# A change to a kernel

A Trainium2 kernel in raw Bass. Each change is traced through the code before it is run; then its result is given, and at the end why.

## The inputs

From the reference program:

~~~python
kernel_name = 'mk_conv_preact_d2_conv_nchw128_1a9ae1'
~~~

The reference program's inputs, by name, type and shape:

~~~text
x: float32 [16, 128, 64, 64]
L0_conv_g_pos: float32 [3, 128, 128, 3, 3]
L0_conv_g_neg: float32 [3, 128, 128, 3, 3]
L0_conv_bias: float32 [128]
L0_conv_input_factor: float32 []
L0_conv_output_factor: float32 []
L1_conv_Wq: float32 [64, 128]
L1_conv_Wk: float32 [64, 128]
L1_conv_Wv: float32 [64, 128]
L1_conv_B: float32 [64, 64]
L1_conv_Wm: float32 [128, 64]
~~~

## The kernel

This version passes the check below. Parts that the changes do not touch are left out, as marked.

~~~python
from contextlib import ExitStack
import concourse.bass as bass
from concourse import mybir
ALU = mybir.AluOpType
ACT = mybir.ActivationFunctionType
F32 = mybir.dt.float32
F16 = mybir.dt.float16
I16 = mybir.dt.int16
P = 128
B, H, W = 16, 64, 64
NP = 3
IC = 64
GROUP = 4
EPS = 1e-5
ROWS = 16
NG = H // ROWS
PX = ROWS * W
# ... lines 18 to 29 left out
Z_ACT = (18, 25, 35, 41)
KV_DVE = (22, 33, 40, 46)
SUMS_DVE = (24, 35, 42, 49)
Z_POOL = (18, 25, 35, 42)
ADD_POOL = (35, 42, 49, 59)
TAIL = {"KV_PE": (20, 26, 32, 36), "SUMS_PE": (22, 28, 34, 38), "MIX_PE": (26, 32, 36, 39),
        "KV_ACT": (20, 26, 32, 36), "SUMS_ACT": (22, 28, 34, 43), "MIX_ACT": (26, 32, 36, 46), "Z_ACT": (18, 23, 29, 35),
        "KV_DVE": (21, 27, 33, 36), "SUMS_DVE": (23, 29, 35, 44), "Z_POOL": (18, 23, 29, 35), "ADD_POOL": (27, 33, 37, 48)}
X_STATS = (0, 2, 4, 6)
X_SPREAD = 9
X_GROUP = 14
X_MOMENTS = 15
COMBINE = (20, 0)
DOUBLE = (17, 35)
# ... lines 44 to 50 stand in the diff
LEVEL = (17, 19, 20, 24)
QUANTISE = (18, 20, 21, 25)
SQUARE = (19, 21, 24, 26)
CUBIC = (20, 22, 27, 33)
TRANSFORM = (26, 29, 3, 11)
HIGH = (30, 32, 6, 14)
LAST_ORDER = (("keys_values", 0), ("keys_values", 1), ("sums", 0), ("keys_values", 2), ("sums", 1),
              ("keys_values", 3), ("queries", 0), ("sums", 2), ("queries", 1), ("sums", 3), ("queries", 2),
              ("mix", 0), ("queries", 3), ("mix", 1), ("mix", 2), ("mix", 3))
LEVELS = 127.0
C = 0.6 / LEVELS
ALPHA = 0.1 * C * C
WSCALE = 64.0
STEP = 2.0 ** -8
# ... lines 65 to 69 left out
def conv_layers_kernel(nc, x, g_pos, g_neg, bias, in_factor, out_factor, Wq, Wk, Wv, Bm, Wm, out):
# ... lines 71 to 75 left out
    with ctx:
        def sb(name, shape, dt=F32):
            return ctx.enter_context(nc.sbuf_tensor(name, shape, dt))
        def sem(name):
            return ctx.enter_context(nc.semaphore(name))
        xr = [sb(f"xr{i}", [P, H * W]) for i in range(RING)]
        f = sb("f", [P, H + 2, W])
        T = sb("T", [P, 2, 3, H // 4, 2, W], F16)
        shared = sb("shared", [P, NP * 4 * 3 * P + 4 * 3 * P])
        y2 = [shared[:, k * PX:(k + 1) * PX] for k in range(2)]
        pieces = [shared[:, 4 * PX + k * HALF:4 * PX + (k + 1) * HALF] for k in range(4)]
        t32 = sb("t32", [P, 3, TILES, 2, W])
        WH = sb("WH", [P, NP, 3, PRODUCTS, P], F16)
        WL = sb("WL", [P, NP, 3, PRODUCTS, P], F16)
        q16 = [sb(f"q16{i}", [P, PX], I16) for i in range(2)]
        m2 = sb("m2", [P, 2, HALF])
        duo = sb("duo", [P, 3, HALF])
        duo_flat = duo[:, :, :].rearrange("p a n -> p (a n)")
        delta = duo_flat[:, 0:PX].rearrange("p (t k c) -> p t k c", k=4, c=W)
        ab = duo_flat[:, PX:PX + HALF].rearrange("p (t e c) -> p t e c", e=2, c=W)
        uall = sb("uall", [P, NP, HPX], I16)
        u = [uall[:, i, :] for i in range(NP)]
        junk = sb("junk", [P, PX], F16)
        zf = pieces[3]
        q32 = pieces[3]
        z32 = sb("z32", [P, PX])
        last_t = T[:, :, :, :, :, :].rearrange("p a b c d e -> p (a b c d e)")
        last_f = f[:, :, :].rearrange("p r w -> p (r w)").bitcast(F16)
        def work(name, dt, size):
            first = sb(name, [P, size], dt) if dt == F16 else pieces[("ek", "ekv", "rec").index(name)]
            half_words = size * (2 if dt == F32 else 1)
            out = [first[:, :] if dt == F16 else first]
            src, at = (last_f, free_f) if name == "rec" else (last_t, free_t)
            for k in range(1, NG):
                piece = src[:, at[0]:at[0] + half_words]
                out.append(piece.bitcast(F32) if dt == F32 else piece)
                at[0] += half_words
            return out
        free_t, free_f = [0], [0]
        zh = work("zh", F16, PX)
        zl = work("zl", F16, PX)
        ek = work("ek", F32, HALF)
        ekv = work("ekv", F32, HALF)
        rec = work("rec", F32, HALF)
        def two(name, shape):
# ... lines 121 to 126 stand in the diff
        hst = sb("hst", [P, NG, 6])
        hmv = sb("hmv", [P, 2])
        hch = sb("hch", [P, 1])
        gin = two("gin", [P, GROUP + 1])
        gst = two("gst", [P, 6])
        gmv = two("gmv", [P, 2])
        gv = two("gv", [P, 1])
        rs = two("rs", [P, 1])
        sc1 = sb("sc1", [P, 1])
        bi1 = sb("bi1", [P, 1])
        bi2 = sb("bi2", [P, 1])
        wqkv = [sb(f"wqkv{i}", [P, 3 * IC], F16) for i in range(2)]
        eb2 = sb("eb2", [P, P])
        wmf = sb("wmf", [P, P])
        ident = sb("ident", [P, P])
        gsum = sb("gsum", [P, P])
        mask = sb("mask", [P, GROUP])
        mask_made = sem("mask_made")
        mhalf = sb("mhalf", [P, 1])
        bcol = sb("bcol", [P, 1])
        inf = sb("inf", [P, 1])
        outf = sb("outf", [P, 1])
        fin = sb("fin", [P, 1])
# ... lines 150 to 154 left out
        eye4 = sb("eye4", [P, P])
        wqk_in, wv_in, bm_in, wm_in = (xr[3][:, NP * CK + n * P:NP * CK + (n + 1) * P] for n in range(4))
        A = [ctx.enter_context(nc.psum_tensor(f"A{i}", [P, 2, HALF], F32)) for i in range(2)]
        low_pair = ctx.enter_context(nc.psum_tensor("B", [P, 2, HALF], F32))
# ... lines 159 to 202 left out
        biased = sem("biased")
        first_done = sem("first_done")
        tail_part = sem("tail_part")
        tail_stats = sem("tail_stats")
        tail_moments = sem("tail_moments")
        leveled = sem("leveled")
        quantised = sem("quantised")
        squared = sem("squared")
        f_ready = sem("f_ready")
        delta_made = sem("delta_made")
        ab_made = sem("ab_made")
        t_ready = sem("t_ready")
        th_ready = sem("th_ready")
        tl_ready = sem("tl_ready")
# ... lines 217 to 222 stand in the diff
        grouped = [sem("grouped0"), sem("grouped1")]
        gstats = [sem("gstats0"), sem("gstats1")]
        gmean = [sem("gmean0"), sem("gmean1")]
        gvar = [sem("gvar0"), sem("gvar1")]
        pool_step = [sem("pool_step0"), sem("pool_step1")]
        scale_made = sem("scale_made")
        scale_ready = sem("scale_ready")
        z_scale = sem("z_scale")
        zf_ready = sem("zf_ready")
        z_made = sem("z_made")
        zl_ready = sem("zl_ready")
        zh_ready = sem("zh_ready")
        last_zf = sem("last_zf")
        last_zl = sem("last_zl")
# ... lines 237 to 253 left out
        def waits_apart(eng, *waits):
            values = [v if isinstance(v, int) else eng.to_reg(v) for _, v in waits]
            eng.wait_ge(consts_made, 1)
            for (s, _), v in zip(waits, values):
                eng.wait_ge(s, v)
# ... lines 259 to 270 left out
        def nth(image, per_image, m, back=0):
            return image * per_image + (m + 1 - back * per_image)
# ... lines 273 to 275 left out
        def second(name, p, slot, images):
            prev2, prev = images[:2]
            last = B - 1 if isinstance(p, int) and p >= B - 1 else None
            if prev2:
                table = TAIL if last and p - 2 == B - 2 else STEADY
# ... lines 281 to 283 left out
            if prev and (images[2] or not last):
                table = TAIL if last and p - 1 == B - 2 else STEADY
# ... lines 286 to 289 left out
        def phases(eng, phase):
# ... lines 291 to 294 left out
            with eng.Fori(2 + RING, B - 5, RING) as p:
                for k in range(RING):
                    phase(p + k, (2 + k) % RING, (True, True, True, True))
            phase(B - 2, (B - 2) % RING, (True, True, True, True))
            phase(B - 1, (B - 1) % RING, (True, True, True, False))
            phase(B, B % RING, (True, True, False, False))
        @block.sync
        def _(sp):
# ... lines 303 to 306 left out
            def store(image, m, k):
                if isinstance(image, int) and image == B - 1:
# ... lines 309 to 334 left out
            for g in range(NG):
                sp.wait_ge(stats_in[0], g + 1)
                load(1, 1, g)
            def phase(p, m, images):
                prev2, prev, cur, nxt = images
# ... lines 340 to 342 left out
                if isinstance(p, int) and p == 0:
                    sp.wait_ge(w_turned, 9)
                    sp.wait_ge(sums_made, NP)
                if isinstance(p, int) and p == 1:
                    sp.wait_ge(w_diff, NP)
                    sp.wait_ge(small_turned, 1)
                if nxt and not (isinstance(p, int) and p + 2 >= B):
                    for g in range(NG):
                        sp.wait_ge(stats_in[0], nth(p + 1, NG, g))
# ... lines 352 to 354 left out
                if prev and cur:
# ... lines 356 to 360 left out
            for k in range(NG):
                sp.wait_ge(stored[k], 16 * B)
        @block.tensor
        def _(pe):
# ... lines 365 to 384 left out
            def taps(bank, plane, parity, h, j, fresh):
                pair, e = PLACE[j]
                tiles = slice(2 * h * TILES, 2 * (h + 1) * TILES)
                out = bank.rearrange("p (t w) -> p t w", w=W)
                for y, lo, hi in ((1, 0, W), (0, 1, W), (2, 0, W - 1)):
# ... lines 390 to 396 left out
            def others_read(p, slots, images):
                prev2, prev, cur, nxt = images
                for slot in slots:
                    if slot == X_GROUP and nxt:
                        pe.wait_ge(gvar[0], nth(p + 1, 1, 0))
                    if slot == X1_GROUP and prev:
# ... lines 403 to 412 left out
            def middle(p, parity, n, j, images):
                prev2, prev, cur, nxt = images
                h, i = divmod(n, NP)
                if j == 2:
# ... lines 417 to 419 left out
                    if not prev and h == 0:
                        pe.wait_ge(w_done, 3 * (i + 1))
                    if prev or n:
# ... lines 423 to 425 left out
                    elif prev:
                        earlier = (not (isinstance(p, int) and p <= 2), prev2, True, True)
                        others_read(p - 1, range(SLOTS - 6, SLOTS), earlier)
                if j == 1 and (prev or n >= 2):
# ... lines 430 to 443 left out
            def group_stats(which, image):
                pe.wait_ge(spread[which], nth(image, 1, 0))
                nc.tensor.matmul(low_pair[:, which, 0:GROUP + 1], gsum[:, :], gin[which][:, :],
# ... lines 447 to 459 left out
            def keys_values(image, k, w):
                pe.wait_ge(zh_ready, nth(image, NG, k))
                if isinstance(image, int) and image == 0 and k == 0:
                    pe.wait_ge(small_done, 1)
                if w:
                    pe.wait_ge(rounded, STEPS * B)
                project(banks[w][0], 1, w, (0, 1))
                project(banks[w][1], 2, w, (0, 1))
                if isinstance(image, int) and image == B - 1 and k % 2 == 0:
                    pe.wait_ge(last_zl, k // 2 + 1)
                elif isinstance(image, int) and image == B - 1:
# ... lines 471 to 475 left out
            def numerator_denominator(image, k, w):
                waits_apart(pe, (ekv_ready, nth(image, NG, k)))
# ... lines 478 to 525 left out
            def phase(p, m, images):
                prev2, prev, cur, nxt = images
                for slot in range(SLOTS):
# ... lines 529 to 531 left out
                    if place >= 4 and n == 0 and prev and cur:
# ... lines 533 to 538 left out
                    if not prev and slot in (2, 3, 4, 8, 9, 10):
                        turn_weights(1 + slot // 6, place - 2)
                    if not prev and slot == 13:
                        turn_small()
                    if slot == X_GROUP and nxt:
# ... lines 544 to 546 left out
                    if slot == X1_GROUP and prev:
# ... lines 548 to 571 left out
        def _(act):
# ... lines 573 to 577 left out
            def small_weights():
                act.wait_ge(small_turned, 1)
                nc.scalar.activation(wqkv[0][:, :], L[0][:, 0:3 * IC], ACT.Identity, scale=WSCALE)
                nc.scalar.activation(wmf[:, :], L[1][:, P:2 * P], ACT.Identity, scale=WSCALE).then_inc(small_high, 1)
# ... lines 582 to 585 left out
            def level(image, m, q):
# ... lines 587 to 589 left out
                if not (isinstance(image, int) and image == 0 and q < 2):
                    act.wait_ge(f_ready, nth(image, NG, q - 2))
                nc.scalar.activation(q16[b][:, :], xr[m][:, q * PX:(q + 1) * PX], ACT.Identity,
                                     bias=bi1[:, :], scale=sc1[:, :]).then_inc(leveled, 1)
            def cubic(image, q):
                b = q % 2
                act.wait_ge(quantised, nth(image, NG, q))
                if not (isinstance(image, int) and image == 0):
                    act.wait_ge(t_ready, nth(image, NG, min(q + 1, NG - 1), 1))
                nc.scalar.activation(f_rows(q), integers(q), ACT.Square, scale=ROOT
                                     ).then_inc(squared, 1)
            def rows_high(image, parity, g):
                act.wait_ge(t_ready, nth(image, NG, g))
                if not (isinstance(image, int) and image == 0):
# ... lines 604 to 607 left out
            def head_stats_x(q):
                act.wait_ge(loaded[q], 16)
                if q == 0:
                    nc.scalar.activation(shift[0][:, :], xr[0][:, 0:1], ACT.Identity, scale=-1.0).then_inc(shifted[0], 1)
                    act.wait_ge(shifted[0], 1)
                else:
                    act.wait_ge(stats_in[0], q)
                for k, func in enumerate((ACT.Identity, ACT.Square)):
                    if k:
                        act.wait_ge(passed[0], q + 2)
                    nc.scalar.activation(junk[:, :], xr[0][:, q * PX:(q + 1) * PX], func, bias=shift[0][:, :],
                                         accum_out=moments[0][:, k, q:q + 1]
                                         ).then_inc(stats_in[0] if k else passed[0], 2)
            def first_scaled():
                d = tap_weights(0)
                act.wait_ge(w_diff, 1)
                for k in range(2):
                    nc.scalar.activation(parts[:, k], d[:, 1 + k], ACT.Identity, scale=-CSCALE / 6
                                         ).then_inc(first_parts, 1)
            def channel_stats(which, src, image, q, before):
                if q == 0:
                    if not (isinstance(image, int) and image == 0):
                        act.wait_ge(spread[which], nth(image, 1, 0, 1))
                    nc.scalar.activation(shift[which][:, :], src[:, 0:1], ACT.Identity, scale=-1.0
                                         ).then_inc(shifted[which], 1)
                    act.wait_ge(shifted[which], nth(image, 1, 0))
                if before:
                    act.wait_ge(stats_in[before[0]], nth(before[1], NG, before[2]))
                for k, func in enumerate((ACT.Identity, ACT.Square)):
                    if k:
                        act.wait_ge(passed[which], nth(image, NG, q))
                    nc.scalar.activation(junk[:, :], src[:, q * PX:(q + 1) * PX], func, bias=shift[which][:, :],
                                         accum_out=moments[which][:, k, q:q + 1]
                                         ).then_inc(stats_in[which] if k else passed[which], 1)
# ... lines 642 to 647 left out
            def last_stats(m):
                act.wait_ge(tail_part, 3)
                act.wait_ge(stats_in[1], nth(B - 1, NG, 1))
                for k, func in enumerate((ACT.Identity, ACT.Square)):
                    if k:
                        act.wait_ge(passed[1], nth(B - 1, NG, 3))
                    nc.scalar.activation(junk[:, :], xr[m][:, 2 * PX:3 * PX], func, bias=shift[1][:, :],
                                         accum_out=moments[1][:, k, 2:3]).then_inc(stats_in[1] if k else passed[1], 2)
# ... lines 656 to 660 left out
            def adc_round(p, n, first):
# ... lines 662 to 665 left out
                nc.scalar.copy(u[i].rearrange("p (t k c) -> p k t c", k=4, c=W)[:, 0:4:3],
                               A[n % 2][:, :, :].rearrange("p e (t w) -> p e t w", w=W)).then_inc(rounded, 1)
            def double(p, h):
                act.wait_ge(rounded, nth(p, STEPS, NP * h))
                act.wait_ge(inner_made, nth(p, STEPS, NP * h))
                nc.scalar.activation(u[0], u[0], ACT.Identity, scale=2.0).then_inc(doubled, 1)
            def add_bias(p, m, h):
                xh = xr[m][:, h * HPX:(h + 1) * HPX]
                nc.scalar.activation(xh, xh, ACT.Identity, bias=bcol[:, :]).then_inc(biased, 1)
            def z_high(image, m, k, w):
                if k == 0:
                    act.wait_ge(z_scale, nth(image, 1, 0))
                nc.scalar.activation(zh[w], xr[m][:, k * PX:(k + 1) * PX], ACT.Identity,
                                     bias=bi2[:, :], scale=rs[1][:, :]).then_inc(zh_ready, 1)
            def z_split(image, m, k):
                if k == 0:
                    act.wait_ge(z_scale, nth(image, 1, 0))
                if k or not (isinstance(image, int) and image == 0):
                    act.wait_ge(zl_ready, nth(image, 2 * NG, 2 * k - 1))
                nc.scalar.activation(z32[:, :], xr[m][:, k * PX:(k + 1) * PX], ACT.Identity,
                                     bias=bi2[:, :], scale=rs[1][:, :]).then_inc(z_made, 1)
                act.wait_ge(z_made, nth(image, NG, k))
                if k or not (isinstance(image, int) and image == 0):
                    act.wait_ge(q_ready, nth(image, NG, k - 1))
                nc.scalar.copy(zh[0], z32[:, :]).then_inc(zh_ready, 1)
            def exponent(image, k, w):
                act.wait_ge(kv_ready, nth(image, NG, k))
                nc.scalar.activation(ek[w], banks[w][0], ACT.Exp, scale=1.0 / WSCALE).then_inc(exp_ready, 1)
            def guess(image, k, w):
# ... lines 695 to 697 left out
                nc.scalar.activation(rec[w], ek[w], ACT.Exp, scale=-1.0).then_inc(guess_ready, 1)
# ... lines 699 to 701 left out
            def evict(image, k):
                act.wait_ge(mix_ready, nth(image, NG, k))
                if k >= 2 or not (isinstance(image, int) and image == 0):
                    act.wait_ge(y_added[k % 2], nth(image, 32, 16 * (k // 2) - 1))
                nc.scalar.activation(y2[k % 2].rearrange("p (r c n) -> p c r n", r=2, n=QUART),
                                     low_pair[:, :, :].rearrange("p c (r n) -> p c r n", r=2), ACT.Identity,
                                     scale=1.0 / WSCALE).then_inc(evicted, 1)
# ... lines 709 to 722 left out
            def phase(p, m, images):
                prev2, prev, cur, nxt = images
                first = not prev
                before, two_before, after = (m + 3) % RING, (m + 2) % RING, (m + 1) % RING
                for slot in range(SLOTS):
# ... lines 728 to 732 left out
                    if place == 0 and n < 2 and prev and cur:
# ... lines 734 to 745 left out
                    if nxt and slot in X_STATS:
                        q = X_STATS.index(slot)
                        stats_x(p + 1, after, q, (0, p + 1, q - 1) if q else (1, p - 1, 1) if prev else (0, p, 3))
                    if not cur and slot == X1_STATS[2]:
                        last_stats(before)
                    if prev and cur and slot in X1_STATS[2:]:
                        q = X1_STATS.index(slot)
                        stats_x1(p - 1, before, q,
                                 (1, p - 1, 2) if q == 3 else (0, p + 1, 3) if nxt else (1, p - 1, 1))
                    if cur and slot in X1_STATS[:2]:
                        q = X1_STATS.index(slot)
                        stats_x1(p, m, q, (1, p, 0) if q else (1, p - 1, 3) if prev else (0, p + 1, 3))
# ... lines 758 to 763 left out
                    if nxt and slot in LEVEL:
                        level(p + 1, after, LEVEL.index(slot))
                    if nxt and slot in SQUARE:
                        cubic(p + 1, SQUARE.index(slot))
                    if nxt and slot in HIGH[:2]:
                        rows_high(p + 1, 1 - m % 2, HIGH.index(slot))
                if not cur and prev:
                    z_high(p - 1, before, 0, 0)
                    z_high(p - 1, before, 1, 1)
                    for k in range(NG):
                        exponent(p - 1, k, k)
                        if k < NG - 2:
                            z_high(p - 1, before, k + 2, k + 2)
                        if k:
                            guess(p - 1, k - 1, k - 1)
                    guess(p - 1, NG - 1, NG - 1)
            nc.scalar.preload_act_table_set("natural_log_exp_and_others")
# ... lines 781 to 786 stand in the diff
            level(0, 0, 0)
            level(0, 0, 1)
            cubic(0, 0)
            cubic(0, 1)
            level(0, 0, 2)
            cubic(0, 2)
            high_weights(0)
            rows_high(0, 0, 0)
            rows_high(0, 0, 1)
            phases(act, phase)
        @block.vector
        def _(dve):
            def weight_sums(i):
                d = tap_weights(i)
# ... lines 801 to 811 left out
                stt(out=left, in0=d[:, 0], scalar=-CSCALE / 6, in1=right, op0=ALU.mult, op1=ALU.add
                    ).then_inc(parts_made, 1)
                stt(out=far, in0=d[:, 0], scalar=CSCALE / 24, in1=right, op0=ALU.mult, op1=ALU.subtract
                    ).then_inc(parts_made, 1)
                dve.wait_ge(parts_made, made + 3)
                nc.vector.tensor_tensor(U[:, i, 0], left, half, ALU.add)
                nc.vector.tensor_tensor(U[:, i, 1], left, half, ALU.subtract)
# ... lines 819 to 821 left out
                stt(out=U[:, i, 2], in0=half, scalar=-0.5, in1=far, op0=ALU.mult, op1=ALU.add)
                stt(out=U[:, i, 3], in0=half, scalar=0.5, in1=far, op0=ALU.mult, op1=ALU.add
                    ).then_inc(sums_made, 1)
            def low_weights(i, y):
                n = 3 * i + y
                dve.wait_ge(w_high, n + 1)
                nc.vector.scalar_tensor_tensor(out=WL[:, i, y, :, :].rearrange("p j o -> p (j o)"),
                                               in0=turned(n), scalar=1.0,
                                               in1=WH[:, i, y, :, :].rearrange("p j o -> p (j o)"),
                                               op0=ALU.mult, op1=ALU.subtract).then_inc(w_done, 1)
            def small_low():
# ... lines 833 to 835 left out
                nc.vector.scalar_tensor_tensor(out=wqkv[1][:, :], in0=L[0][:, 0:3 * IC], scalar=WSCALE,
                                               in1=wqkv[0][:, :], op0=ALU.mult, op1=ALU.subtract
                                               ).then_inc(small_done, 1)
            def head_sums():
                count = 2.0 * PX
                nc.vector.memset(moments[0][:, :, 3], 0.0).then_inc(head_moments, 1)
                for i, q in enumerate((1, 3)):
                    dve.wait_ge(loaded[q], 16)
                    for h in range(2):
                        at = q * PX + h * HALF
                        nc.vector.bn_stats(hst[:, 2 * i + h, :], xr[0][:, at:at + HALF]).then_inc(head_stats, 1)
                dve.wait_ge(head_stats, NG)
                nc.vector.bn_aggr(hmv[:, :], hst[:, :, :].rearrange("p a b -> p (a b)")).then_inc(head_stats, 1)
                dve.wait_ge(head_stats, NG + 1)
                dve.wait_ge(shifted[0], 1)
                nc.vector.tensor_scalar(hch[:, :], hmv[:, 0:1], shift[0][:, :], None, ALU.add).then_inc(head_stats, 1)
                dve.wait_ge(head_stats, NG + 2)
                nc.vector.tensor_scalar(moments[0][:, 0, 1:2], hch[:, :], count, None, ALU.mult).then_inc(head_moments, 1)
                nc.vector.scalar_tensor_tensor(out=hmv[:, 0:1], in0=hch[:, :], scalar=hch[:, :], in1=hmv[:, 1:2],
                                               op0=ALU.mult, op1=ALU.add).then_inc(head_stats, 1)
# ... lines 856 to 879 stand in the diff
                nc.vector.bn_stats(gst[which][:, :], sums[:, 0:GROUP]).then_inc(gstats[which], 1)
                waits_apart(dve, (gstats[which], nth(image, 1, 0)))
                nc.vector.bn_aggr(gmv[which][:, :], gst[which][:, :]).then_inc(gmean[which], 1)
                dve.wait_ge(gmean[which], nth(image, 1, 0))
                nc.vector.tensor_scalar(gv[which][:, :], sums[:, GROUP:GROUP + 1], -1.0 / (GROUP * H * W),
                                        gmv[which][:, 1:2], ALU.mult, ALU.add).then_inc(gvar[which], 1)
            def quantise(image, q):
                dve.wait_ge(leveled, nth(image, NG, q))
                nc.vector.tensor_scalar(integers(q), q16[q % 2][:, :], LEVELS, -LEVELS, ALU.min, ALU.max
                                        ).then_inc(quantised, 1)
            def cubic_f(image, q):
                dve.wait_ge(squared, nth(image, NG, q))
                nc.vector.scalar_tensor_tensor(out=f_rows(q), in0=f_rows(q), scalar=KAPPA, in1=integers(q),
                                               op0=ALU.add, op1=ALU.mult).then_inc(f_ready, 1)
            def mixed(p, slot):
# ... lines 895 to 897 left out
                return () if isinstance(p, int) and p == 0 else (p - 1, STEPS - 1)
            def transform(image, g, mixed):
                dve.wait_ge(f_ready, nth(image, NG, min(g + 1, NG - 1)))
                if not (isinstance(image, int) and image == 0 and g == 0):
# ... lines 902 to 906 left out
                flat = duo_flat[:, 0:PX].rearrange("p (k w) -> p k w", w=W)
                nc.vector.tensor_tensor(flat, f[:, at + 2:at + 2 + ROWS, :], f[:, at:at + ROWS, :], ALU.subtract
                                        ).then_inc(delta_made, 1)
                mid = f[:, at + 1:at + 1 + ROWS, :].rearrange("p (t r) w -> p t (r w)", r=4)
                nc.vector.scalar_tensor_tensor(out=ab.rearrange("p t e w -> p t (e w)"),
                                               in0=mid[:, :, 0:2 * W], scalar=-4.0, in1=mid[:, :, 2 * W:4 * W],
                                               op0=ALU.mult, op1=ALU.add).then_inc(ab_made, 1)
                dve.wait_ge(delta_made, nth(image, NG, g))
                nc.vector.scalar_tensor_tensor(out=t32[:, 0].rearrange("p t e w -> p t (e w)"),
                                               in0=delta[:, :, 0:2].rearrange("p t e w -> p t (e w)"), scalar=-4.0,
                                               in1=delta[:, :, 2:4].rearrange("p t e w -> p t (e w)"),
                                               op0=ALU.mult, op1=ALU.add)
                for e, c in ((0, 2.0), (1, -2.0)):
                    nc.vector.scalar_tensor_tensor(out=t32[:, 1, :, e, :], in0=delta[:, :, 1], scalar=c,
                                                   in1=delta[:, :, 2], op0=ALU.mult, op1=ALU.add)
                dve.wait_ge(ab_made, nth(image, NG, g))
                nc.vector.tensor_tensor(t32[:, 2, :, 0, :], ab[:, :, 1, :], ab[:, :, 0, :], ALU.add)
                nc.vector.tensor_tensor(t32[:, 2, :, 1, :], ab[:, :, 1, :], ab[:, :, 0, :], ALU.subtract
                                        ).then_inc(t_ready, 1)
            def head_rows_low(g):
                for pair in range(3):
# ... lines 928 to 930 left out
                    last = nc.vector.tensor_tensor(low, t32[:, pair, :, :, :].rearrange("p t e w -> p (t e w)"),
                                                   high, ALU.subtract)
                last.then_inc(tl_ready, 1)
            def mix_middle(p, n, images):
                prev2, prev, cur, nxt = images
                h, i = divmod(n, NP)
                bank = A[n % 2]
                rows = u[i].rearrange("p (t k c) -> p t k c", k=4, c=W)
                minus, plus = duo[:, 0, :], duo[:, 1, :]
                def tiles(t):
                    return t.rearrange("p (t w) -> p t w", w=W)
# ... lines 942 to 945 left out
                elif prev:
                    dve.wait_ge(mid_mixed, nth(p - 1, STEPS, STEPS - 1))
                for g, slot in enumerate(TRANSFORM):
                    if n * 6 - 2 < slot <= n * 6 + 4 and (nxt or g > 1):
                        dve.wait_ge(t_ready, nth(p if g > 1 else p + 1, NG, g))
                if not n and (not prev or TRANSFORM[1] > 28):
                    dve.wait_ge(t_ready, nth(p, NG, 1))
                if i == 0 and (prev or h):
                    dve.wait_ge(summed, nth(p, HALVES, h - 1))
                if i == 1 and (prev or h):
                    dve.wait_ge(first_done, nth(p, HALVES, h - 1))
                near, far = bank[:, 0, :], bank[:, 1, :]
                nc.vector.tensor_tensor(minus, near, m2[:, 0, :], ALU.subtract)
                nc.vector.tensor_tensor(plus, far, m2[:, 1, :], ALU.add).then_inc(plus_made, 1)
                dve.wait_ge(plus_made, nth(p, STEPS, n))
                nc.vector.tensor_tensor(near, near, m2[:, 0, :], ALU.add)
                nc.vector.tensor_tensor(far, far, m2[:, 1, :], ALU.subtract).then_inc(minus_made, 1)
                dve.wait_ge(minus_made, nth(p, STEPS, n))
                nc.vector.scalar_tensor_tensor(out=rows[:, :, 2], in0=tiles(plus), scalar=4.0, in1=tiles(near),
                                               op0=ALU.mult, op1=ALU.add)
                nc.vector.scalar_tensor_tensor(out=rows[:, :, 1], in0=tiles(far), scalar=2.0, in1=tiles(minus),
                                               op0=ALU.mult, op1=ALU.add).then_inc(inner_made, 1)
                dve.wait_ge(inner_made, nth(p, STEPS, n))
                nc.vector.tensor_tensor(near, near, plus, ALU.add)
                nc.vector.scalar_tensor_tensor(out=far, in0=far, scalar=8.0, in1=minus, op0=ALU.mult, op1=ALU.add
                                               ).then_inc(mid_mixed, 1)
            def combine_planes(p, h):
# ... lines 973 to 978 left out
                nc.vector.tensor_tensor(u[1], u[0], u[1], ALU.add).then_inc(summed, 1)
            def first_residual(p, m, h):
# ... lines 981 to 986 left out
                nc.vector.tensor_tensor(u[1], u[1], u[2], ALU.add).then_inc(combined, 1)
                dve.wait_ge(combined, nth(p, HALVES, h))
                dve.wait_ge(biased, nth(p, HALVES, h))
                nc.vector.scalar_tensor_tensor(out=xh, in0=u[1], scalar=fin[:, :], in1=xh, op0=ALU.mult, op1=ALU.add
                                               ).then_inc(first_done, 1)
            def last_residual(m):
                p, h = B - 1, 1
# ... lines 994 to 997 left out
                for c in range(2):
# ... lines 999 to 1001 left out
                                            ).then_inc(clipped_last if c else tail_part, 1)
                    if c:
                        dve.wait_ge(clipped_last, nth(p, HALVES, h))
                    else:
                        dve.wait_ge(tail_part, 1)
                    nc.vector.tensor_tensor(u[1][:, cols], u[1][:, cols], u[2][:, cols], ALU.add
                                            ).then_inc(combined if c else tail_part, 1)
                    if c:
                        dve.wait_ge(combined, nth(p, HALVES, h))
                    else:
                        dve.wait_ge(tail_part, 2)
                    nc.vector.scalar_tensor_tensor(out=xh, in0=u[1][:, cols], scalar=fin[:, :], in1=xh,
                                                   op0=ALU.mult, op1=ALU.add).then_inc(first_done if c else tail_part, 1)
# ... lines 1015 to 1020 stand in the diff
                dve.wait_ge(tail_stats, 2)
                nc.vector.bn_aggr(hmv[:, :], hst[:, 0:2, :].rearrange("p a b -> p (a b)")).then_inc(tail_stats, 1)
                dve.wait_ge(tail_stats, 3)
                nc.vector.tensor_scalar(hch[:, :], hmv[:, 0:1], shift[1][:, :], None, ALU.add).then_inc(tail_stats, 1)
                dve.wait_ge(tail_stats, 4)
                nc.vector.tensor_scalar(moments[1][:, 0, 3:4], hch[:, :], count, None, ALU.mult).then_inc(tail_moments, 1)
                nc.vector.scalar_tensor_tensor(out=hmv[:, 0:1], in0=hch[:, :], scalar=hch[:, :], in1=hmv[:, 1:2],
                                               op0=ALU.mult, op1=ALU.add).then_inc(tail_stats, 1)
                dve.wait_ge(tail_stats, 5)
                nc.vector.tensor_scalar(moments[1][:, 1, 3:4], hmv[:, 0:1], count, None, ALU.mult).then_inc(tail_moments, 1)
                dve.wait_ge(tail_moments, 2)
            def weighted_values(image, k, w):
                dve.wait_ge(exp_ready, nth(image, NG, k))
                nc.vector.scalar_tensor_tensor(out=ekv[w], in0=banks[w][1], scalar=1.0 / WSCALE, in1=ek[w],
                                               op0=ALU.mult, op1=ALU.mult).then_inc(ekv_ready, 1)
            def ratio(image, k, w):
# ... lines 1037 to 1041 left out
                nc.vector.scalar_tensor_tensor(out=by_half(rec[w]), in0=sums[w][0], scalar=2.0, in1=by_half(rec[w]),
                                               op0=ALU.subtract, op1=ALU.mult).then_inc(refined, 1)
# ... lines 1044 to 1047 left out
            def last_ratio_of(k):
                image = B - 1
# ... lines 1050 to 1052 left out
                nc.vector.scalar_tensor_tensor(out=by_half(rec[k]), in0=sums[k][0], scalar=2.0, in1=by_half(rec[k]),
                                               op0=ALU.subtract, op1=ALU.mult).then_inc(refined, 1)
                dve.wait_ge(refined, nth(image, NG, k))
                nc.vector.tensor_tensor(by_half(rec[k]), sums[k][1], by_half(rec[k]), ALU.mult).then_inc(last_ratio, 1)
            def last_gate(k):
                dve.wait_ge(q_ready, nth(B - 1, NG, k))
# ... lines 1059 to 1061 left out
            def second_residual(image, m, k, w):
                dve.wait_ge(mix_ready, nth(image, NG, k))
                for h in range(2):
                    xh = xr[m][:, k * PX:(k + 1) * PX].rearrange("p (r c n) -> p c r n", r=2, n=QUART)[:, h]
                    last = nc.vector.scalar_tensor_tensor(out=xh, in0=by_half(banks[w][h]), scalar=1.0 / WSCALE,
                                                          in1=xh, op0=ALU.mult, op1=ALU.add)
                last.then_inc(second_done, 1)
            def last_z_low(image, m, k):
# ... lines 1070 to 1072 left out
                nc.vector.tensor_scalar(z32, xr[m][:, k * PX:(k + 1) * PX], rs[1][:, :], bi2[:, :],
                                        ALU.mult, ALU.add).then_inc(last_zf, 1)
                dve.wait_ge(last_zf, k // 2 + 1)
                dve.wait_ge(zh_ready, nth(image, NG, k))
                nc.vector.tensor_tensor(zl[k], z32, zh[k], ALU.subtract).then_inc(last_zl, 1)
# ... lines 1078 to 1084 left out
            def phase(p, m, images):
                prev2, prev, cur, nxt = images
                first = not prev
                before, two_before = (m + 3) % RING, (m + 2) % RING
                for slot in range(SLOTS):
# ... lines 1090 to 1096 left out
                    second_layer(p, m, slot, images)
                    if cur and place == 4:
                        mix_middle(p, n, images)
                    if first and slot == 5:
                        weight_sums(2)
                    if first and slot == 15:
                        small_low()
                    if prev and slot == COMBINE[1]:
                        combine_planes(p - 1, 1)
                    if cur and slot in TRANSFORM[2:]:
                        g = TRANSFORM.index(slot)
                        transform(p, g, mixed(p, slot))
                    if prev and cur and slot == RESIDUAL[1]:
                        first_residual(p - 1, before, 1)
# ... lines 1111 to 1122 stand in the diff
                        combine_planes(p, 0)
                    if cur and slot == RESIDUAL[0]:
                        first_residual(p, m, 0)
                    if nxt and slot in QUANTISE:
                        quantise(p + 1, QUANTISE.index(slot))
                    if nxt and slot in CUBIC:
                        cubic_f(p + 1, CUBIC.index(slot))
                    if nxt and slot in TRANSFORM[:2]:
                        transform(p + 1, TRANSFORM.index(slot), mixed(p, slot))
                if not cur:
                    last_z_low(p - 1, before, 0)
                    weighted_values(p - 1, 0, 0)
                    last_z_low(p - 1, before, 2)
                    weighted_values(p - 1, 1, 1)
                    for k in range(NG):
                        last_ratio_of(k)
                        if k < NG - 2:
                            weighted_values(p - 1, k + 2, k + 2)
                        if k:
                            last_gate(k - 1)
                    last_gate(NG - 1)
                    for k in range(NG):
                        second_residual(p - 1, before, k, k)
            nc.vector.memset(bm_in, 0.0).then_inc(zeroed, 1)
            nc.vector.memset(eb2[:, :], 0.0).then_inc(zeroed, 1)
            for r in (0, H + 1):
                nc.vector.memset(f[:, r, :], 0.0).then_inc(pads_zero, 1)
            dve.wait_ge(const_step, 2)
# ... lines 1151 to 1157 stand in the diff
            cubic_f(0, 0)
            cubic_f(0, 1)
            dve.wait_ge(pads_zero, 2)
            quantise(0, 2)
            transform(0, 0, ())
            cubic_f(0, 2)
            for y in range(3):
                low_weights(0, y)
            transform(0, 1, ())
            head_rows_low(1)
            weight_sums(1)
            phases(dve, phase)
        @block.gpsimd
        def _(pool):
# ... lines 1172 to 1177 left out
            pool.wait_ge(c, 2)
            nc.gpsimd.tensor_scalar(eye4[:, :], ident[:, :], CSCALE, None, ALU.mult).then_inc(c, 1)
            gs = gsum[:, :].rearrange("p (b j) -> p b j", j=GROUP)
            pool.wait_ge(c, 4)
            nc.gpsimd.affine_select(out=gs, in_=gs, compare_op=ALU.is_ge, fill=0.0, base=0,
                                    pattern=[[-GROUP, P // GROUP], [0, GROUP]], channel_multiplier=1).then_inc(c, 1)
            pool.wait_ge(c, 5)
            nc.gpsimd.affine_select(out=gs, in_=gs, compare_op=ALU.is_ge, fill=0.0, base=GROUP - 1,
                                    pattern=[[GROUP, P // GROUP], [0, GROUP]], channel_multiplier=-1).then_inc(c, 1)
            pool.wait_ge(c, 6)
            nc.gpsimd.memset(mhalf[:, :], -0.5).then_inc(consts_made, 1)
            pool.wait_ge(consts_made, 1)
            pool.wait_ge(mask_made, 1)
            def weight_difference(i):
# ... lines 1192 to 1197 stand in the diff
                nc.gpsimd.tensor_scalar(rs[which][:, :], gv[which][:, :], EPS, None, ALU.add).then_inc(s, 1)
                pool.wait_ge(s, nth(image, 2, 0))
                nc.gpsimd.tensor_tensor(rs[which][:, :], rs[which][:, :], mhalf[:, :], ALU.pow).then_inc(s, 1)
            def scale_x(image):
                inverse_std(0, image)
                pool.wait_ge(pool_step[0], nth(image, 2, 1))
                if not (isinstance(image, int) and image == 0):
                    pool.wait_ge(leveled, nth(image, NG, NG - 1, 1))
                else:
                    pool.wait_ge(factor_scaled, 1)
                nc.gpsimd.tensor_tensor(sc1[:, :], rs[0][:, :], inf[:, :], ALU.mult).then_inc(scale_made, 1)
                waits_apart(pool, (scale_made, nth(image, 1, 0)))
                nc.gpsimd.tensor_scalar(bi1[:, :], gmv[0][:, 0:1], sc1[:, :], -1.0, ALU.mult, ALU.mult
                                        ).then_inc(scale_ready, 1)
            def scale_z(image):
                inverse_std(1, image)
                waits_apart(pool, (pool_step[1], nth(image, 2, 1)))
                nc.gpsimd.tensor_scalar(bi2[:, :], gmv[1][:, 0:1], rs[1][:, :], -1.0, ALU.mult, ALU.mult
                                        ).then_inc(z_scale, 1)
            def z_rest(image, k):
                for h in range(2):
                    cols = slice(h * HALF, (h + 1) * HALF)
                    waits_apart(pool, (zh_ready, nth(image, NG, k)))
                    nc.gpsimd.tensor_tensor(zl[0][:, cols], z32[:, cols], zh[0][:, cols], ALU.subtract
                                            ).then_inc(zl_ready, 1)
            def z_low(image, m, k, w):
                for h in range(2):
                    c = 2 * k + h
                    done = 2 * (k // 2) + h
                    if done == 0:
                        waits_apart(pool, (z_scale, nth(image, 1, 0)))
                    else:
                        waits_apart(pool, (zl_ready, nth(image, 2 * NG, done - 1)))
                    nc.gpsimd.tensor_scalar(zf, xr[m][:, c * HALF:(c + 1) * HALF], rs[1][:, :],
                                            bi2[:, :], ALU.mult, ALU.add).then_inc(zf_ready, 1)
# ... lines 1233 to 1235 left out
                    nc.gpsimd.tensor_tensor(zl[w][:, cols], zf, zh[w][:, cols], ALU.subtract
                                            ).then_inc(zl_ready, 1)
            def rows_low(image, parity, g):
                for pair in range(3):
                    waits_apart(pool, (th_ready, nth(image, NP * NG, NP * g + pair)))
                    high, low = (T[:, part, pair, g * TILES:(g + 1) * TILES, :, :]
                                 .rearrange("p t e w -> p (t e w)") for part in range(2))
                    last = nc.gpsimd.tensor_tensor(low, t32[:, pair, :, :, :].rearrange("p t e w -> p (t e w)"),
                                                   high, ALU.subtract)
                last.then_inc(tl_ready, 1)
            def add_mix(image, m, k):
                waits_apart(pool, (evicted, nth(image, NG, k)))
                nc.gpsimd.dma_start(xr[m][:, k * PX:(k + 1) * PX], y2[k % 2], accum_op=ALU.add
                                    ).then_inc(y_added[k % 2], 16)
            def second_layer(p, m, slot, images):
                at = second("Z_POOL", p, slot, images)
                if at:
                    z_rest(at[0], at[2])
                at = second("ADD_POOL", p, slot, images)
                if at:
                    add_mix(at[0], (m + at[1]) % RING, at[2])
            def phase(p, m, images):
                prev2, prev, cur, nxt = images
# ... lines 1259 to 1264 stand in the diff
                        rows_low(p + 1, 1 - m % 2, LOW.index(slot))
                    if nxt and slot == X_MOMENTS:
                        scale_x(p + 1)
                    if prev and slot == X1_MOMENTS:
                        scale_z(p - 1)
                if not cur:
                    for k in (1, 3):
                        z_low(p - 1, before, k, k)
            weight_difference(0)
            scale_x(0)
            weight_difference(1)
            rows_low(0, 0, 0)
            pool.wait_ge(sums_made, 2)
# ... lines 1278 to 1281 left out
_OUT = ((B, P, H, W), "float32")
# ... lines 1283 to 1298 left out
~~~

## The check

Each version is built for the chip and then run in the instruction-level simulator with its race detector on. The run must end, and the outputs must be finite and agree with the reference within bounds. A version can fail by a data race, a semaphore race, a deadlock, NaN or inf, wrong values, a read of memory that it has not written, or a refusal by the build. The simulator fills memory that was never written with NaN and refuses most reads of bytes that still belong to an earlier tile. The race detector takes semaphore waits and drains, with what follows from them, as order. Queue order serves between TensorE's matmuls and transposes, except in the row-tile case below; on another engine it does not order a compute instruction's write after an earlier compute instruction's read, whatever the distance. It also counts as data races, when nothing orders them, two engines on one PSUM bank and 32-partition quadrant, reads included; two matmuls from different row tiles of one tiling mode into one bank and quadrant; and two Pool instructions in which different Q7 cores both read or both write the same 16 partitions, the cores being counted from each operand's start partition. A wait on an engine's compute instruction covers its earlier compute instructions. Most reads of SBUF or PSUM bytes last written under another tensor's name are refused, padding included.

## Change 1, to the kernel above

~~~diff
--- before.py
+++ after.py
@@ -44,7 +44,7 @@
 RESIDUAL = (23, 8)
 BIAS = (17, 32)
 X1_STATS = (26, 31, 8, 9)
-X1_SPREAD = 12
+X1_SPREAD = 11
 X1_GROUP = 15
 LOW = (28, 33, 8, 11)
 X1_MOMENTS = 15
@@ -121,6 +121,7 @@
             return [sb(f"{name}{i}", shape) for i in range(2)]
         shift = two("shift", [P, 1])
         moments = [sb(f"moments{i}", [P, 2, NG]) for i in range(2)]
+        pairs = [sb(f"pairs{i}", [P, 2, NG // 2]) for i in range(2)]
         total = two("total", [P, 2])
         mean = two("mean", [P, 1])
         chan = two("chan", [P, 1])
@@ -217,6 +218,7 @@
         stats_in = [sem("stats_in0"), sem("stats_in1")]
         shifted = [sem("shifted0"), sem("shifted1")]
         passed = [sem("passed0"), sem("passed1")]
+        paired = [sem("paired0"), sem("paired1")]
         totalled = [sem("totalled0"), sem("totalled1")]
         averaged = [sem("averaged0"), sem("averaged1")]
         spread = [sem("spread0"), sem("spread1")]
@@ -781,6 +783,10 @@
             act.wait_ge(consts_made, 1)
             head_stats_x(0)
             head_stats_x(2)
+            act.wait_ge(mask_made, 1)
+            act.wait_ge(averaged[0], 2)
+            nc.scalar.activation(gin[0][:, 0:GROUP], mask[:, :], ACT.Identity, scale=chan[0][:, :]
+                                 ).then_inc(spread[0], 1)
             act.wait_ge(factors_loaded, 16 * 3)
             nc.scalar.activation(inf[:, :], inf[:, :], ACT.Identity, scale=LEVELS).then_inc(factor_scaled, 1)
             first_scaled()
@@ -856,24 +862,21 @@
                 dve.wait_ge(head_stats, NG + 3)
                 nc.vector.tensor_scalar(moments[0][:, 1, 1:2], hmv[:, 0:1], count, None, ALU.mult).then_inc(head_moments, 1)
                 dve.wait_ge(head_moments, 3)
-            def spread_stats(which, image):
+            def spread_head():
                 N = float(H * W)
-                dve.wait_ge(stats_in[which], nth(image, NG, NG - 1))
-                dve.wait_ge(passed[which], nth(image, NG, NG - 1))
-                nc.vector.tensor_reduce(total[which][:, :], moments[which][:, :, :], mybir.AxisListType.X, ALU.add
-                                        ).then_inc(totalled[which], 1)
-                dve.wait_ge(totalled[which], nth(image, 1, 0))
-                nc.vector.tensor_scalar(mean[which][:, :], total[which][:, 0:1], 1.0 / N, None, ALU.mult
-                                        ).then_inc(averaged[which], 1)
-                dve.wait_ge(averaged[which], nth(image, 2, 0))
-                nc.vector.scalar_tensor_tensor(out=gin[which][:, GROUP:GROUP + 1], in0=total[which][:, 0:1],
-                                               scalar=mean[which][:, :], in1=total[which][:, 1:2],
+                dve.wait_ge(stats_in[0], NG)
+                dve.wait_ge(passed[0], NG)
+                nc.vector.tensor_reduce(total[0][:, :], moments[0][:, :, :], mybir.AxisListType.X, ALU.add
+                                        ).then_inc(totalled[0], 1)
+                dve.wait_ge(totalled[0], 1)
+                nc.vector.tensor_scalar(mean[0][:, :], total[0][:, 0:1], 1.0 / N, None, ALU.mult
+                                        ).then_inc(averaged[0], 1)
+                dve.wait_ge(averaged[0], 1)
+                nc.vector.scalar_tensor_tensor(out=gin[0][:, GROUP:GROUP + 1], in0=total[0][:, 0:1],
+                                               scalar=mean[0][:, :], in1=total[0][:, 1:2],
                                                op0=ALU.mult, op1=ALU.subtract)
-                nc.vector.tensor_scalar(chan[which][:, :], mean[which][:, :], shift[which][:, :], None, ALU.subtract
-                                        ).then_inc(averaged[which], 1)
-                dve.wait_ge(averaged[which], nth(image, 2, 1))
-                nc.vector.tensor_scalar(gin[which][:, 0:GROUP], mask[:, :], chan[which][:, :], None, ALU.mult
-                                        ).then_inc(spread[which], 1)
+                nc.vector.tensor_scalar(chan[0][:, :], mean[0][:, :], shift[0][:, :], None, ALU.subtract
+                                        ).then_inc(averaged[0], 1)
             def group_moments(which, image):
                 sums = low_pair[:, which, :]
                 dve.wait_ge(grouped[which], nth(image, 1, 0))
@@ -1015,6 +1018,7 @@
             def last_sums(m):
                 count = 1.0 * PX
                 dve.wait_ge(first_done, HALVES * B)
+                dve.wait_ge(spread[1], B - 1)
                 for h in range(2):
                     at = 3 * PX + h * HALF
                     nc.vector.bn_stats(hst[:, h, :], xr[m][:, at:at + HALF]).then_inc(tail_stats, 1)
@@ -1111,12 +1115,8 @@
                     if not cur and slot == 3:
                         last_residual(before)
                         last_sums(before)
-                    if nxt and slot == X_SPREAD:
-                        spread_stats(0, p + 1)
                     if nxt and slot == X_MOMENTS:
                         group_moments(0, p + 1)
-                    if prev and slot == X1_SPREAD:
-                        spread_stats(1, p - 1)
                     if prev and slot == X1_MOMENTS:
                         group_moments(1, p - 1)
                     if cur and slot == COMBINE[0]:
@@ -1151,7 +1151,7 @@
             nc.vector.tensor_reduce(mask[:, :], ident[:, :].rearrange("p (b j) -> p j b", j=GROUP),
                                     mybir.AxisListType.X, ALU.add).then_inc(mask_made, 1)
             head_sums()
-            spread_stats(0, 0)
+            spread_head()
             group_moments(0, 0)
             weight_sums(0)
             quantise(0, 1)
@@ -1192,6 +1192,27 @@
                 pool.wait_ge(g_loaded[i], 32)
                 gi = gp[:, i * CK:(i + 1) * CK]
                 nc.gpsimd.tensor_tensor(gi, gi, gn[:, i * CK:(i + 1) * CK], ALU.subtract).then_inc(w_diff, 1)
+            def spread_stats(which, image):
+                N = float(H * W)
+                if isinstance(image, int) and image == B - 1 and which:
+                    pool.wait_ge(tail_moments, 2)
+                waits_apart(pool, (stats_in[which], nth(image, NG, NG - 1)), (passed[which], nth(image, NG, NG - 1)))
+                nc.gpsimd.tensor_tensor(pairs[which][:, :, :], moments[which][:, :, 0:2], moments[which][:, :, 2:4],
+                                        ALU.add).then_inc(paired[which], 1)
+                waits_apart(pool, (paired[which], nth(image, 1, which - 1)))
+                nc.gpsimd.tensor_tensor(total[which][:, :], pairs[which][:, :, 0], pairs[which][:, :, 1], ALU.add
+                                        ).then_inc(totalled[which], 1)
+                waits_apart(pool, (totalled[which], nth(image, 1, 0)))
+                nc.gpsimd.tensor_scalar(mean[which][:, :], total[which][:, 0:1], 1.0 / N, None, ALU.mult
+                                        ).then_inc(averaged[which], 1)
+                waits_apart(pool, (averaged[which], nth(image, 2, 0)))
+                nc.gpsimd.tensor_scalar(chan[which][:, :], mean[which][:, :], shift[which][:, :], None, ALU.subtract
+                                        ).then_inc(averaged[which], 1)
+                nc.gpsimd.tensor_scalar(gin[which][:, GROUP:GROUP + 1], total[which][:, 0:1], mean[which][:, :],
+                                        total[which][:, 1:2], ALU.mult, ALU.subtract)
+                waits_apart(pool, (averaged[which], nth(image, 2, 1)))
+                nc.gpsimd.tensor_scalar(gin[which][:, 0:GROUP], mask[:, :], chan[which][:, :], None, ALU.mult
+                                        ).then_inc(spread[which], 1)
             def inverse_std(which, image):
                 s = pool_step[which]
                 waits_apart(pool, (gvar[which], nth(image, 1, 0)))
@@ -1259,6 +1280,10 @@
                 before, two_before = (m + 3) % RING, (m + 2) % RING
                 for slot in range(SLOTS):
                     second_layer(p, m, slot, images)
+                    if nxt and slot == X_SPREAD:
+                        spread_stats(0, p + 1)
+                    if prev and slot == X1_SPREAD:
+                        spread_stats(1, p - 1)
                     if cur and slot in LOW[2:]:
                         rows_low(p, m % 2, LOW.index(slot))
                     if nxt and slot in LOW[:2]:
~~~

### Trace

1. The hunks, in order.
   - `X1_SPREAD` goes from 12 to 11.
   - New SBUF tensors `pairs0/1` of [P, 2, 2] fp32, and new semaphores `paired0/1`.
   - ACT prologue: after the head statistics it waits `mask_made` 1 and `averaged[0]` 2, writes `gin[0][:, 0:4]`, and increments `spread[0]`.
   - DVE: `spread_stats` becomes `spread_head`, for image 0 only. It writes `total[0]`, `mean[0]`, `gin[0]` column 4 and `chan[0]`.
   - `last_sums` gains a wait for `spread[1]` at B-1 = 15.
   - The DVE phase loses both spread calls, and the DVE prologue calls `spread_head()`.
   - Pool gains `spread_stats(which, image)`, which touches `pairs, total, mean, chan, gin`, and its phase calls it at slots 9 and 11.

2. Counts, with `nth(image, per, m)` = image*per + m + 1.
   - For `which` 0, Pool starts at image 1. `paired[0]` becomes 1 and the wait is `nth(1, 1, -1)` = 1. Image 7 gives 7 against 7, image 15 gives 15.
   - For `which` 1, Pool starts at image 0. The wait is `nth(0, 1, 0)` = 1, and image 15 gives 16 after sixteen increments.
   - `totalled[0]` is 1 from the head, then 2 for image 1, and the wait is 2. `averaged[0]` is 2 from the head, then 3 and 4, and the waits are `nth(1,2,0)` = 3 and 4.
   - `spread[0]` is 1 from ACT, then 2 at image 1. The `which - 1` therefore matches the skipped head image.

3. Head chain. Can ACT and DVE wait on each other?
   - `head_stats_x(0)` and `(2)` add 2 each to `passed[0]` and `stats_in[0]`, giving 4 and 4 before ACT's new wait.
   - DVE makes `mask_made` before `head_sums`, which needs `shifted[0]`, already incremented by ACT. `spread_head` waits 4 and 4, then raises `averaged[0]` to 1 and 2.
   - ACT passes and increments `spread[0]`, and only then does `group_moments(0, 0)` need PE. There is no cycle.
   - Is column 4 of `gin[0]` complete when PE reads? The `scalar_tensor_tensor` precedes the `chan` instruction on DVE. ACT waits the latter's increment, and PE waits ACT's. Transitive order closes it.
   - `scale=chan[0][:, :]` is a [P,1] pointer operand. The Trainium skill's ScalarE page allows that for scale, and `mask * chan` is the old product.

4. Pool instruction legality. All operands are SBUF, so the PSUM ban for GPSIMD is not met. `moments[:, :, 0:2]`, `moments[:, :, 2:4]` and `pairs` are each [P,2,2]. `pairs[:, :, 0]` and `total` are [P,2]. Two pointer scalars also occur in `z_low`, both fp32. The result `total0*mean - total1` equals the removed instruction's. Every operand starts at partition 0, so each Q7 core stays on its own 16 partitions.

5. Read-after-write on Pool.
   - `pairs` is waited through `paired`, `total` through `totalled`, `mean` through the first `averaged` increment and `chan` through the second. The column 4 instruction comes after the `averaged` first wait, so both its scalars are ready.
   - `shift` and `moments` come from ACT and are covered by `stats_in` and `passed`, except column 3 of `moments[1]` for the last image (step 9). `mask` is covered by `pool.wait_ge(mask_made, 1)` in the Pool prologue.
   - `pairs` is written under its own name before its first read.

6. Write-after-read across images. Queue order is no help here.
   - `pairs` is rewritten after the earlier `totalled` wait.
   - The column 4 instruction has no increment and still reads `total` and `mean`. Can the next image overwrite them? The next rewrite needs the next image's `stats_in`. ACT's q = 0 first does `act.wait_ge(spread[which], nth(image, 1, 0, 1))`, and the `spread` increment is on a later Pool instruction than column 4. Closed, and likewise for `chan`, `shift` and `moments`.
   - At image 1 of `which` 0, ACT's own head increment satisfies that wait, and ACT had waited `averaged[0]` 2 from DVE. DVE's head reads are therefore ordered before Pool's writes.
   - `gin` is read by PE. Pool rewrites it a phase later, after `inverse_std` waited `gvar`. That increment follows DVE's `grouped` wait on the matmul.

7. Does the removed DVE work take an order with it? Its self-waits drained earlier DVE instructions at slots 9 and 12.
   - `mix_middle` at slot 10 rewrites `u[1]` after `first_residual` at slot 8. It waits `first_done` at `nth(p, 2, -1)` = 2p, which includes that residual.
   - At slot 16 the code waits `t_ready` for g = 3, since 10 < 11 <= 16. At slot 10 no transform falls in 4 < slot <= 10, and g = 2 was waited at slot 4.
   - `cubic_f` at slot 20 writes `f` after the slot 11 transform's reads, which the slot 16 wait covers.
   - `group_moments` rewrites `gmv` after its older `gvar` instruction read it. `grouped` follows `spread`, which Pool issued after waiting the older `gvar`. Closed.

8. PE previously learned DVE progress through `spread`; now it learns Pool and ACT progress. `group_stats` writes `low_pair`. The printed DVE readers of that pair, the older `group_moments`, are ordered through `gvar`. The waits around slots 14 and 15 and the `sums` banks are left out, so an inherited order there cannot be checked. ACT order still arrives through `stats_in`.

9. Last image. DVE writes column 3 of `moments[1]` at phase 16 slot 3, and Pool reads image 14's at phase 15 slot 11. The new `dve.wait_ge(spread[1], B - 1)` is 15 = `nth(14, 1, 0)`, so the read is finished. For image 15, Pool waits `tail_moments` 2, the second of the two column 3 writes. `stats_in[1]` reaches 60 + 2 + 2 = 64 = `nth(15, 4, 3)`. `passed[1]` is the same. The image is a Python int there, so the branch is taken.

10. Deadlock.
    - Pool at slot 9 sits behind `rows_low` g = 2 (slot 8), which needs DVE slot 3 and ACT slot 6, and behind `add_mix` k = 1 at slot 6. The steady MIX table for PE and ACT is left out.
    - At slot 11 the spread call precedes `rows_low` g = 3, which would wait for ACT's slot 14. It needs only ACT slots 8 and 9. PE's slots 14 and 15 therefore do not stand behind that.
    - In phase 16, Pool has k = 2 at slot 1 (tail entry 37) before the spread. ACT's evict for it is at entry 36, slot 0. `add_mix` k = 3 is at 48, slot 12, after the spread. DVE's wait for `spread[1]` 15 needs only Pool's phase 15. No cycle appears.

11. Semaphore races. `totalled[0]`, `averaged[0]` and `spread[0]` now have two incrementing engines. Can Pool's increments meet the head's waits? Pool's first increment needs image 1's `stats_in`, which ACT raises after its head wait and its own `spread[0]` increment. DVE's head waits also lie before `averaged[0]` 2. The `spread[1]` increment to 16 follows `tail_moments`, after DVE's wait for 15. Ordered.

12. The riskiest new access is Pool's unsignalled column 4 read of `total` and `mean`, closed by ACT's q = 0 wait on `spread`. The last-image rewrite of `moments[1]` is closed by the wait for B - 1. No fault is left in the printed lines; the remaining doubt is the hidden PSUM bank order of step 8. The forecast is a pass.

Verdict before the run: it passes the check (chance of passing: 83 in 100).

### Result

The version passed the check. It also gave the right result on a Trainium2 chip.

## Why change 1 passed

A near version failed with a data race:

~~~text
RaceCondition: Single-core race (core 0)
WRITE(moments1) without proper synchronization with prior op READ(moments1) which is Pool instruction #673, but this WRITE is only synchronized with Pool instructions through #671.
Prior Instruction I-14750 :  PL TensorTensor wait:S[passed1]>=64 out=[dt.float32@pairs1_set:[[4, 128], [1, 4]]] in=[dt.float32@moments1_set:[[8, 128], [4, 2], [1, 2]], dt.float32@moments1_set+2:[[8, 128], [4, 2], [1, 2]]] op=AluOpType.add  update:S[paired1]++1
[cut]
~~~

From that version to this one:

~~~diff
--- before.py
+++ after.py
@@ -867,5 +867,4 @@
                 dve.wait_ge(stats_in[0], NG)
                 dve.wait_ge(passed[0], NG)
-                nc.vector.memset(pairs[0][:, :, :], 0.0).then_inc(paired[0], 1)
                 nc.vector.tensor_reduce(total[0][:, :], moments[0][:, :, :], mybir.AxisListType.X, ALU.add
                                         ).then_inc(totalled[0], 1)
@@ -1020,4 +1019,5 @@
                 count = 1.0 * PX
                 dve.wait_ge(first_done, HALVES * B)
+                dve.wait_ge(spread[1], B - 1)
                 for h in range(2):
                     at = 3 * PX + h * HALF
@@ -1195,8 +1195,10 @@
             def spread_stats(which, image):
                 N = float(H * W)
+                if isinstance(image, int) and image == B - 1 and which:
+                    pool.wait_ge(tail_moments, 2)
                 waits_apart(pool, (stats_in[which], nth(image, NG, NG - 1)), (passed[which], nth(image, NG, NG - 1)))
                 nc.gpsimd.tensor_tensor(pairs[which][:, :, :], moments[which][:, :, 0:2], moments[which][:, :, 2:4],
                                         ALU.add).then_inc(paired[which], 1)
-                waits_apart(pool, (paired[which], nth(image, 1, 0)))
+                waits_apart(pool, (paired[which], nth(image, 1, which - 1)))
                 nc.gpsimd.tensor_tensor(total[which][:, :], pairs[which][:, :, 0], pairs[which][:, :, 1], ALU.add
                                         ).then_inc(totalled[which], 1)
~~~

The weakest place is column 3 of `moments[1]` for image 15. ACT fills the other columns, while DVE's `last_sums` writes `moments[1][:, 0, 3:4]` and `moments[1][:, 1, 3:4]`. ACT alone brings `stats_in[1]` and `passed[1]` to 64: 60 for fifteen images, 2 from two ordinary quarters, and 2 more because `last_stats` increments by 2. Those waits therefore say nothing about DVE's writes.

Here `pool.wait_ge(tail_moments, 2)` makes Pool wait for the second of them, so its `tensor_tensor` into `pairs[1]` reads finished sums. In the kernel before the change the reader was DVE itself, after `last_sums` had ended with `dve.wait_ge(tail_moments, 2)`.

The near version lacked Pool's wait. Its message names Pool's TensorTensor with `wait:S[passed1]>=64`, which is image 15's read, against a WRITE of `moments1` ordered only through Pool instruction #671. The writer is not named; it is likely one of the two DVE column 3 writes.

The deciding rule, that accesses on different engines need semaphore order, comes from the check and the message. The Trainium skill's architecture page agrees: engines run in parallel and synchronise only through semaphores. With the line missing, Pool could also sum stale column 3 values on a chip (not run).

The trace in hindsight. The forecast was right. Step 9 decided it: it counts `stats_in[1]` and `passed[1]` to 64 and sees Pool wait for the second `tail_moments` increment. Step 12 picks the column 4 read as riskiest and does not name that wait. The wait for `spread[1]` at 15, credited in step 12, repeats an order that already existed: `group_moments(1, 14)` waits `grouped[1]`, which follows PE's wait for `spread[1]` 15. Steps 8 and 10 rested partly on left-out lines, about the hidden PSUM bank order and the steady MIX table. The pass settles both doubts for the simulator, and the separate chip run gave the right result.

To carry over. When a reduction moves to another engine, list every engine that writes its input, special last-iteration writers included. Check that the new reader waits on each one's own semaphore or gets its writes in transitive order, as in step 3, since a count raised by 2 can be complete while another engine's part is missing.
